# Two-stage attention block with pooled spatial gate and convolutional refinement

A Trainium2 kernel in Tile, and a series of changes to it. Each change is traced through the code, then its result is given.

`attend` walks through units of 384 queries; each unit goes through its 18 key blocks in `NG` groups of `G`. TensorE writes scores into `ps_sc`, ScalarE takes `Exp` into `pt` tiles, `add_up` sums those tiles into `u["acc"]` on VectorE and GpSimd, and `weigh` accumulates the weighted values in `u["av"]` one group later. After a unit's last group, `total` forms the softmax sum `u["l"]` in the single `ps_pj` slot, `take` copies `u["av"]` out, and `divide` and the output projections follow in later groups through `sums` and `due`. Lane generators such as `project` and `layer1` are stepped between these at a pace set by `until`. Two rows of `checks` collect sums and reciprocals, from which the kernel later tells whether the usual path was sound.

## The inputs

The reference program's inputs, by name, type and shape:

~~~text
x: float32 [4, 256, 48, 48]
L0_conv_w_qkv: float32 [1536, 256]
L0_conv_w_out: float32 [256, 512]
L0_conv_b_out: float32 [256]
L1_conv_w_h1: float32 [256, 1, 11, 3]
L1_conv_w_v1: float32 [256, 1, 3, 11]
L1_conv_w_h2: float32 [256, 1, 11, 3]
L1_conv_w_v2: float32 [256, 1, 3, 11]
L1_conv_bn_gamma: float32 [256]
L1_conv_bn_beta: float32 [256]
L1_conv_bn_mean: float32 [256]
L1_conv_bn_var: float32 [256]
L2_conv_theta_w: float32 [64, 256]
L2_conv_theta_b: float32 [64]
L2_conv_phi_w: float32 [64, 256]
L2_conv_phi_b: float32 [64]
L2_conv_g_w: float32 [64, 256]
L2_conv_g_b: float32 [64]
L2_conv_W_w: float32 [256, 64]
L2_conv_W_b: float32 [256]
L2_conv_bn_gamma: float32 [256]
L2_conv_bn_beta: float32 [256]
L3_conv_attn_w1: float32 [64, 256]
L3_conv_attn_w2: float32 [256, 64]
L3_conv_refine_w: float32 [256, 1, 3, 3]
L3_conv_refine_b: float32 [256]
~~~

## The kernel

This version passes the check below. Parts that the changes do not touch are left out, as marked.

~~~python
from contextlib import ExitStack
from itertools import chain
import concourse.bass as bass
import concourse.tile as tile
from concourse import mybir
from concourse.masks import make_identity
from concourse._compat import with_exitstack
F32 = mybir.dt.float32
AF = mybir.ActivationFunctionType
ALU = mybir.AluOpType
AX = mybir.AxisListType
P = 128
HW = 48
N = HW * HW
NK = 2
HEADS = 8
D = 64
NPAIR = HEADS // 2
JB = N // P
SL = 384
NSL = N // SL
IC = 2 * SL
NIC = N // IC
IBC = IC // P
ATT_SCALE = 10.0
GN_EPS = 1e-5
BN_EPS = 1e-5
IN_EPS = 1e-5
SLOPE = 0.01
AS = 16
GRID = 13
PAD = 6
V_BOUT, V_G1, V_B1, V_M1, V_V1, V_WB, V_G2, V_B2, V_RB = range(9)
def _taps():
    at = set()
    for a in range(11):
        for b in range(3):
            at.add((a - 5, b - 1))
            at.add((b - 1, a - 5))
            at.add((a - 5, (b - 1) - (a - 5)))
            at.add(((b - 1) - (a - 5), a - 5))
    return sorted(at)
TAPS = _taps()
def _drain(gen):
    for _ in gen:
        pass
G = 3
NG = JB // G
PAIRED = (1, 2, 3, 4)
NCH = NSL
L2C = NSL // 2
HALF = N // 2
SUM_HI = 1e25
INV_HI = 1e20
def usual_path(
    tc, x, wqkv, wout, vecs, dww, thphi_w, thphi_b, g_w, g_b, W_w, attn_w1, attn_w2, refine_w, out
):
    nc = tc.nc
    B = x.shape[0]
    ctx = ExitStack()
    cpool = ctx.enter_context(tc.tile_pool(name="const", bufs=1))
    xpool = ctx.enter_context(tc.tile_pool(name="x", bufs=1))
    small = ctx.enter_context(tc.tile_pool(name="small", bufs=2))
    ps_sc = ctx.enter_context(tc.tile_pool(name="ps_sc", bufs=3, space=bass.MemoryType.PSUM))
    ps_av = ctx.enter_context(tc.tile_pool(name="ps_av", bufs=1, space=bass.MemoryType.PSUM))
    ps_pj = ctx.enter_context(tc.tile_pool(name="ps_pj", bufs=1, space=bass.MemoryType.PSUM))
    def sc_tile():
        return ps_sc.tile([P, 2, 512], F32, tag="sc", name="sc")
    def pj_tile():
        return ps_pj.tile([P, 512], F32, tag="pj", name="pj")
    xv = x.rearrange("b (k p) n -> p k b n", p=P)
    ov = out.rearrange("b (k p) n -> p k b n", p=P)
    X = [xpool.tile([P, NK, N], F32, tag=f"x{b}", name=f"x{b}") for b in range(B)]
    def load_x(b):
        for k in range(NK):
            nc.sync.dma_start(X[b][:, k, :], xv[:, k, b, :])
    load_x(0)
    vec = cpool.tile([P, 9, NK], F32, name="vec")
    nc.scalar.dma_start(vec, vecs)
    dw = cpool.tile([P, 4, NK, 33], F32, name="dw")
    nc.scalar.dma_start(dw, dww)
    wtp = thphi_w.rearrange("(k p) o -> p k o", p=P)
    wth = cpool.tile([P, NK, D], F32, name="wth")
    nc.scalar.dma_start(wth, wtp[:, :, 0:D])
    wph = cpool.tile([P, NK, 2, D], F32, name="wph")
    for r in range(2):
        nc.scalar.dma_start(wph[:, :, r, :], wtp[:, :, D:P])
    thphib = cpool.tile([P, 2], F32, name="thphib")
    for r in (0, D):
        nc.scalar.dma_start(thphib[r : r + D, :], thphi_b)
    gw = cpool.tile([P, NK, D], F32, name="gw")
    nc.scalar.dma_start(gw, g_w.rearrange("(k p) o -> p k o", p=P))
    gb = cpool.tile([P, D], F32, name="gb")
    nc.scalar.dma_start(gb, g_b.to_broadcast([P, D]))
    Ww = cpool.tile([P, NK * P], F32, name="Ww")
    for r in (0, D):
        nc.scalar.dma_start(Ww[r : r + D, :], W_w)
    w1 = cpool.tile([P, NK, D], F32, name="w1")
    nc.scalar.dma_start(w1, attn_w1.rearrange("(k p) o -> p k o", p=P))
    w2 = cpool.tile([D, NK * P], F32, name="w2")
    nc.scalar.dma_start(w2, attn_w2)
    rfw = cpool.tile([P, NK, 9], F32, name="rfw")
    nc.scalar.dma_start(rfw, refine_w)
    wo = cpool.tile([P, NPAIR, NK * P], F32, name="wo")
    nc.scalar.dma_start(wo, wout.rearrange("(c p) o -> p c o", p=P))
    ident = cpool.tile([P, P], F32, name="ident")
    make_identity(nc, ident)
    gmat = cpool.tile([P, P], F32, name="gmat")
# ... lines 109 to 117 left out
    ones = cpool.tile([P, D], F32, name="ones")
    nc.gpsimd.memset(ones, 1.0)
    mhalf = cpool.tile([P, NK], F32, name="mhalf")
    nc.gpsimd.memset(mhalf, -0.5)
    nb1 = cpool.tile([P, NK], F32, name="nb1")
    nc.vector.tensor_scalar(nb1, vec[:, V_B1, :], -1.0, None, ALU.mult)
    NU = B * NPAIR * NCH + B * L2C
    checks = cpool.tile([P, 2, NU], F32, name="checks")
    bst = cpool.tile([P, NK, B * NSL, 6], F32, name="bst")
    def rsqrt(o, i):
        nc.gpsimd.tensor_tensor(o, i, mhalf[:, : i.shape[1]], ALU.pow)
    GN_TICKS = 8
    def gn(b, res):
        st = small.tile([P, NK, NSL, 6], F32, tag="gn_st", name="gn_st")
        for k in range(NK):
            for s in range(NSL):
                nc.vector.bn_stats(st[:, k, s, :], X[b][:, k, s * SL : (s + 1) * SL])
                if s % 2:
                    yield
        mv = small.tile([P, NK, 2], F32, tag="gn_mv", name="gn_mv")
        for k in range(NK):
            nc.vector.bn_aggr(mv[:, k, :], st[:, k].rearrange("p s f -> p (s f)"))
        yield
        ps = pj_tile()
        nc.tensor.matmul(ps[:, 0:NK], lhsT=gmat, rhs=mv[:, :, 0], start=True, stop=True)
        gm = small.tile([P, NK], F32, tag="gn_gm", name="gn_gm")
        nc.vector.tensor_copy(gm, ps[:, 0:NK])
        dev = small.tile([P, NK], F32, tag="gn_dev", name="gn_dev")
        nc.vector.tensor_sub(dev, mv[:, :, 0], gm)
        sq = small.tile([P, NK], F32, tag="gn_sq", name="gn_sq")
# ... lines 148 to 152 left out
        gv = small.tile([P, NK], F32, tag="gn_gv", name="gn_gv")
        nc.vector.tensor_scalar(gv, ps[:, 0:NK], GN_EPS, None, ALU.add)
        rs = small.tile([P, NK], F32, tag="gn_rs", name="gn_rs", bufs=6)
        rsqrt(rs, gv)
        nb = small.tile([P, NK], F32, tag="gn_nb", name="gn_nb", bufs=6)
        nc.vector.scalar_tensor_tensor(nb, gm, -1.0, rs, ALU.mult, ALU.mult)
        res["rs"], res["nb"], res["dev"] = rs, nb, dev
        yield
    main = ExitStack()
    strict = ExitStack()
    strict.enter_context(
# ... lines 164 to 171 left out
    big = keep.enter_context(tc.tile_pool(name="big", bufs=2))
    wqp = main.enter_context(tc.tile_pool(name="wq", bufs=1))
    xsp = main.enter_context(tc.tile_pool(name="xs", bufs=2))
    op = main.enter_context(tc.tile_pool(name="o", bufs=2))
    ppool = main.enter_context(tc.tile_pool(name="pt", bufs=7))
    apool = main.enter_context(tc.tile_pool(name="acc", bufs=2))
    hpool = main.enter_context(tc.tile_pool(name="half", bufs=1))
    rpool = main.enter_context(tc.tile_pool(name="rinv", bufs=1))
    lp = main.enter_context(tc.tile_pool(name="l1", bufs=1))
    def scores(u, j):
        ps = sc_tile()
        for h in range(2):
            r = slice(h * D, (h + 1) * D)
            nc.tensor.matmul(
                ps[:, h, :SL], lhsT=u["of"]["k"][r, j * P : (j + 1) * P],
                rhs=u["of"]["q"][r, u["qc"]],
                start=True, stop=True,
            )
        pt = ppool.tile([P, 2, SL], F32, tag="pt", name="pt")
        nc.scalar.activation(pt, ps[:, :, :SL], AF.Exp)
        u["pt"][j] = pt
    def value(u, j, h):
        v = u["of"]["v"]
        return v[:, j, h * D : (h + 1) * D] if v.shape[2] == P else v[:, j, :]
    def weigh(u, j):
        if j == 0:
            u["av"] = ps_av.tile([P, 512], F32, tag="av", name="av")
        pt = u["pt"].pop(j)
        for h in range(2):
            r = slice(h * D, (h + 1) * D)
            nc.tensor.matmul(
                u["av"][r, :SL], lhsT=value(u, j, h), rhs=pt[:, h, :],
                start=j == 0, stop=j == JB - 1,
            )
    def add_up(u, g):
        pts = [u["pt"][j] for j in range(g * G, (g + 1) * G)]
        half = u.pop("half", None)
        if g in PAIRED:
            u["half"] = hpool.tile([P, 2, SL], F32, tag="half", name="half")
            nc.gpsimd.tensor_add(u["half"], pts[0], pts[1])
            pts = pts[2:]
        if g == 0:
            u["acc"] = apool.tile([P, 2, SL], F32, tag="acc", name="acc")
            nc.vector.tensor_add(u["acc"], pts[0], pts[1])
            pts = pts[2:]
        if half is not None:
            nc.vector.tensor_add(u["acc"], u["acc"], half)
        for pt in pts:
            nc.vector.tensor_add(u["acc"], u["acc"], pt)
    def total(u):
        u["l"] = pj_tile()
        for h in range(2):
            nc.tensor.matmul(
                u["l"][h * D : (h + 1) * D, :SL], lhsT=ones, rhs=u["acc"][:, h, :],
                start=True, stop=True,
            )
        u["rinv"] = rpool.tile([P, SL], F32, tag="rinv", name="rinv")
        nc.vector.reciprocal(u["rinv"], u["l"][:, :SL])
        i = u["i"]
        junk = rpool.tile([P, SL], F32, tag="junk", name="junk")
        nc.scalar.activation(
            junk, u["l"][:, :SL], AF.Identity, accum_out=checks[:, 0, i : i + 1]
        )
    def take(u):
        u["araw"] = rpool.tile([P, SL], F32, tag="araw", name="araw")
        nc.scalar.copy(u["araw"], u["av"][:, :SL])
    finished = {}
    def divide(u):
        i = u["i"]
        junk = rpool.tile([P, SL], F32, tag="junk", name="junk")
        nc.vector.tensor_mul(u["o"](), u["araw"], u["rinv"])
        finished[u["b"]] = finished.get(u["b"], 0) + 1
        nc.scalar.activation(
            junk, u["rinv"], AF.Identity, accum_out=checks[:, 1, i : i + 1]
        )
    sums, due = {}, {}
    def merged(lanes):
        totals = [sum(n for _, n in lane) for lane in lanes]
        gens = [chain(*(g for g, _ in lane)) for lane in lanes]
        at = [0] * len(lanes)
        live = set(range(len(lanes)))
        while live:
            i = min(live, key=lambda i: (at[i] + 0.5) / totals[i])
            at[i] += 1
            if next(gens[i], gens) is gens:
                live.discard(i)
            else:
                yield
    def attend(phases):
        groups = []
        for units, lanes in phases:
            st = {"gen": None, "lanes": lanes, "n": len(units) * NG, "at": 0, "done": 0}
            groups += [(u, g, st) for u in units for g in range(NG)]
        prev = None
        def finish(t):
            for fn in due.pop(t, ()):
                fn()
        for t, (u, g, st) in enumerate(groups):
            for j in range(g * G, (g + 1) * G):
                scores(u, j)
            if prev is not None:
                add_up(*prev)
            if st["gen"] is None:
                lanes = [lane for lane in st["lanes"]() if lane]
                st["total"] = sum(n for lane in lanes for _, n in lane)
                st["gen"] = merged(lanes)
            st["at"] += 1
            until = -(-st["total"] * st["at"] // (st["n"] - 3))
            if t in due:
                finish(t)
            elif st["done"] < until and next(st["gen"], st) is not st:
                st["done"] += 1
            if t in sums:
                total(sums.pop(t))
            if prev is not None:
                pu, pg = prev
                for j in range(pg * G, (pg + 1) * G):
                    weigh(pu, j)
                if pg == NG - 1:
                    take(pu)
                    sums[t + 1] = pu
                    due.setdefault(t + 2, []).append(lambda pu=pu: divide(pu))
                    for i, fn in enumerate(pu["after"]):
                        due.setdefault(t + 3 + i, []).append(fn)
            while st["done"] < until and next(st["gen"], st) is not st:
                st["done"] += 1
            if st["at"] == st["n"] - 1:
                _drain(st["gen"])
            prev = (u, g)
        pu, pg = prev
        add_up(pu, pg)
        for j in range(pg * G, (pg + 1) * G):
            weigh(pu, j)
        take(pu)
        for t in sorted(due):
            finish(t)
        total(pu)
        divide(pu)
        for fn in pu["after"]:
            fn()
    wqv = wqkv.rearrange("(k p) (t c) -> p k t c", p=P, t=3)
    PAIR_TICKS = 3 * NCH + 2
    def project(b, norm, pair):
        p = pair["p"]
        w = wqp.tile([P, NK, 3, P], F32, tag="w", name="w")
        for k in range(NK):
            nc.sync.dma_start(w[:, k], wqv[:, k, :, p * P : (p + 1) * P])
        xs = {}
        def fetch(s):
            xs[s] = xsp.tile([P, NK, SL], F32, tag="xs", name="xs")
            nc.sync.dma_start(xs[s], xv[:, :, b, s * SL : (s + 1) * SL])
        def normed(s):
            for k in range(NK):
                nc.vector.tensor_scalar(
                    xs[s][:, k, :], xs[s][:, k, :], norm["rs"][:, k : k + 1],
                    norm["nb"][:, k : k + 1], ALU.mult, ALU.add,
                )
        fetch(0)
        q = big.tile([P, N], F32, tag="q", name="q")
        kk = big.tile([P, N], F32, tag="k", name="k")
        v = big.tile([P, JB, P], F32, tag="v", name="v")
        pair["q"], pair["k"], pair["v"] = q, kk, v
        ss = small.tile([P, 2, NSL], F32, tag="ss", name="ss")
        yield
        normed(0)
        for s in range(NCH):
            cols = slice(s * SL, (s + 1) * SL)
            if s + 1 < NCH:
                fetch(s + 1)
            for t, to in ((0, q), (1, kk)):
                ps = pj_tile()
                for k in range(NK):
                    nc.tensor.matmul(
                        ps[:, :SL], lhsT=w[:, k, t, :], rhs=xs[s][:, k, :],
                        start=k == 0, stop=k == NK - 1,
                    )
                nc.vector.tensor_copy(to[:, cols], ps[:, :SL])
                nc.scalar.activation(
                    ps[:, :SL], ps[:, :SL], AF.Square, accum_out=ss[:, t, s : s + 1]
                )
                yield
            ps = pj_tile()
            for i in range(SL // P):
                for k in range(NK):
                    nc.tensor.matmul(
                        ps[:, i * P : (i + 1) * P], lhsT=xs[s][:, k, i * P : (i + 1) * P],
                        rhs=w[:, k, 2, :], start=k == 0, stop=k == NK - 1,
                    )
            j0 = s * (SL // P)
            nc.scalar.copy(
                v[:, j0 : j0 + SL // P, :].rearrange("p j d -> p (j d)"), ps[:, :SL]
            )
            if s + 1 < NCH:
                normed(s + 1)
            yield
        n2 = small.tile([P, 2], F32, tag="n2", name="n2")
        nc.vector.tensor_reduce(n2, ss, AX.X, ALU.add)
        nc.vector.tensor_scalar(n2, n2, 1e-24, None, ALU.max)
        rn = small.tile([P, 2], F32, tag="rn", name="rn")
        rsqrt(rn, n2)
        sc = small.tile([P, 1], F32, tag="qsc", name="qsc")
# ... lines 373 to 376 left out
    OUT_PROJS = NPAIR * NCH * NK
    def until(cond):
        while not cond():
            yield
    def out_proj(b, p, c, o):
        cols = slice(c * SL, (c + 1) * SL)
        def one(k):
# ... lines 384 to 386 left out
            )
            xs = X[b][:, k, cols]
            if p == 0:
                nc.vector.scalar_tensor_tensor(
                    xs, ps[:, :SL], vec[:, V_BOUT, k : k + 1], xs, ALU.add, ALU.add
                )
            else:
                nc.vector.tensor_add(xs, ps[:, :SL], xs)
            projected[b] = projected.get(b, 0) + 1
        return one
    def l0_unit(b, p, c, pair, i):
        u = {"pt": {}, "i": i, "qc": slice(c * SL, (c + 1) * SL), "b": ("l0", b)}
        hold = {}
        def o_tile():
            hold["o"] = op.tile([P, SL], F32, tag="o", name="o")
            return hold["o"]
        u["o"] = o_tile
        u["after"] = [
            (lambda k=k: out_proj(b, p, c, hold["o"])(k)) for k in range(NK)
        ]
        u["of"] = pair
        return u
    grid = lp.tile([P, NK, GRID * GRID], F32, name="grid")
    nc.gpsimd.memset(grid, 0.0)
# ... lines 411 to 426 left out
    inv1 = lp.tile([P, NK], F32, name="inv1")
    v1 = lp.tile([P, NK], F32, name="v1")
# ... lines 429 to 431 left out
    TAPS_A_TICK = 3
    L1_TICKS = 2 * 8 + -(-len(TAPS) // TAPS_A_TICK) + 1 + 3
    def layer1(b, k, norm):
        xb = X[b][:, k, :].rearrange("p (r c) -> p r c", c=HW)
        pd = lp.tile([P, AS + 2 * PAD, AS + 2 * PAD], F32, tag="pd", name="pd")
        nc.gpsimd.memset(pd, 0.0)
        for half in range(2):
            r0, nr = ((0, 25), (22, 26))[half]
            t1f = lp.tile([P, 26 * HW], F32, tag="t1", name="t1")
            t1 = t1f.rearrange("p (r c) -> p r c", c=HW)
            t2 = lp.tile([P, 26, HW + 1], F32, tag="t2", name="t2")
            xr = xb[:, r0 : r0 + nr]
            nc.vector.tensor_max(t1[:, :nr, 0:47], xr[:, :, 0:47], xr[:, :, 1:48])
            nc.scalar.copy(t1[:, :nr, 47:48], xr[:, :, 47:48])
            yield
            nc.vector.tensor_max(t2[:, :nr, 2:49], t1[:, :nr, 0:47], t1[:, :nr, 1:48])
            nc.scalar.copy(t2[:, :nr, 1:2], t1[:, :nr, 0:1])
            yield
            nc.vector.tensor_max(
                t1[:, 0 : nr - 1, :], t2[:, 0 : nr - 1, 1:49], t2[:, 1:nr, 1:49]
            )
            if half:
                nc.scalar.copy(t1[:, nr - 1, :], t2[:, nr - 1, 1:49])
            yield
            if half == 0:
                nc.vector.tensor_max(t2[:, 2:25, 1:49], t1[:, 0:23, :], t1[:, 1:24, :])
                nc.scalar.copy(t2[:, 1, 1:49], t1[:, 0, :])
            else:
                nc.vector.tensor_max(t2[:, 0:25, 1:49], t1[:, 0:25, :], t1[:, 1:26, :])
            yield
            r = 1 - half
            nc.scalar.activation(
                t2[:, r:25, 1:49], t2[:, r:25, 1:49], AF.Identity,
                bias=norm["nb"][:, k : k + 1], scale=norm["rs"][:, k : k + 1],
            )
            nc.scalar.copy(t2[:, r:25, 0:1], t2[:, r:25, 2:3])
            if half == 0:
                nc.scalar.copy(t2[:, 0, :], t2[:, 2, :])
            yield
            tf = lp.tile([P, 26 * HW], F32, tag="t1", name="tf")
# ... lines 472 to 483 left out
            )
            p0 = PAD + half * h2
            nc.scalar.mul(pd[:, p0 : p0 + h2, PAD : PAD + AS], ta[:, 0:h2], 1.0 / 64.0)
            yield
        acc = lp.tile([P, AS, AS], F32, tag="l1acc", name="l1acc")
        for i, (dr, dc) in enumerate(TAPS):
# ... lines 490 to 492 left out
            if i == 0:
                nc.vector.tensor_scalar(acc, src, w, None, ALU.mult)
            else:
                nc.vector.scalar_tensor_tensor(acc, src, w, acc, ALU.mult, ALU.add)
            if i % TAPS_A_TICK == TAPS_A_TICK - 1 or i == len(TAPS) - 1:
                yield
        gate = lp.tile([P, AS, AS], F32, tag="gate", name="gate")
        nc.vector.tensor_scalar(
            acc, acc, vec[:, V_M1, k : k + 1], inv1[:, k : k + 1], ALU.subtract, ALU.mult
        )
        nc.scalar.activation(gate, acc, AF.Exp, bias=nb1[:, k : k + 1], scale=-1.0)
        nc.vector.tensor_scalar(gate, gate, 1.0, None, ALU.add)
        nc.vector.reciprocal(gate, gate)
        nc.vector.tensor_scalar(acc, gate, norm["nb"][:, k : k + 1], None, ALU.mult)
        nc.vector.tensor_scalar(
            gate, gate, norm["rs"][:, k : k + 1], 1.0, ALU.mult, ALU.add
# ... lines 509 to 511 left out
        up = gate.unsqueeze(3).to_broadcast([P, AS, AS, 3])
        up2 = acc.unsqueeze(3).to_broadcast([P, AS, AS, 3])
        for i in range(3):
            nc.gpsimd.tensor_mul(xg[:, :, i], xg[:, :, i], up)
            yield
        for i in range(3):
            nc.vector.tensor_add(xg[:, :, i], xg[:, :, i], up2)
    L2_TICKS = 3 * NCH + 1
    def project2(b, norm, s2):
        kd = big.tile([P, N], F32, tag="k", name="kd")
        qv = big.tile([P, N], F32, tag="q", name="qv")
        qd = qv[:, 0:HALF]
        v = qv[:, HALF:N].rearrange("p (j d) -> p j d", d=D)
        s2["k"], s2["q"], s2["v"] = kd, qd, v
        xs = {}
        def normed(s):
            xs[s] = xsp.tile([P, NK, SL], F32, tag="xs", name="xs")
            for k in range(NK):
                nc.vector.tensor_scalar(
                    xs[s][:, k, :], X[b][:, k, s * SL : (s + 1) * SL],
                    norm["rs"][:, k : k + 1], norm["nb"][:, k : k + 1], ALU.mult, ALU.add,
                )
        normed(0)
        yield
        for s in range(NCH):
            cols = slice(s * SL, (s + 1) * SL)
            if s + 1 < NCH:
                normed(s + 1)
            ps = pj_tile()
            for k in range(NK):
                nc.tensor.matmul(
                    ps[:, :SL], lhsT=wph[:, k].rearrange("p r d -> p (r d)"),
                    rhs=xs[s][:, k, :], start=k == 0, stop=k == NK - 1,
                )
            nc.vector.tensor_scalar(kd[:, cols], ps[:, :SL], thphib[:, 1:2], None, ALU.add)
# ... lines 547 to 551 left out
            for k in range(NK):
                nc.tensor.matmul(
                    ps[r, :SL], lhsT=wth[:, k, :], rhs=xs[s][:, k, :],
                    start=k == 0, stop=k == NK - 1,
                )
# ... lines 557 to 563 left out
            for i in range(nj):
                for k in range(NK):
                    nc.tensor.matmul(
                        ps[:, i * D : (i + 1) * D], lhsT=xs[s][:, k, i * P : (i + 1) * P],
                        rhs=gw[:, k, :], start=k == 0, stop=k == NK - 1,
                    )
# ... lines 570 to 575 left out
    Y = {}
    def y_of(b):
        if b // 2 not in Y:
            Y[b // 2] = big.tile([P, 2, HALF], F32, tag="v", name="y")
        return Y[b // 2][:, b % 2, :]
    def w_mul(b, k, s):
        r = slice(D * (s // L2C), D * (s // L2C) + D)
        c = s % L2C
        ps = pj_tile()
        nc.tensor.matmul(
            ps[:, :SL], lhsT=Ww[r, k * P : (k + 1) * P],
            rhs=y_of(b)[r, c * SL : (c + 1) * SL], start=True, stop=True,
        )
        return ps
    W_TICKS = NK * NSL
    def w_stats(b):
        for k in range(NK):
            for s in range(NSL):
                ps = w_mul(b, k, s)
                nc.vector.bn_stats(bst[:, k, b * NSL + s, :], ps[:, :SL])
                yield
    def l2_unit(b, c, s2, i):
        return {
            "pt": {}, "i": i, "qc": slice(c * SL, (c + 1) * SL), "of": s2, "after": [],
            "b": ("l2", b),
            "o": lambda: y_of(b)[:, c * SL : (c + 1) * SL],
        }
# ... lines 603 to 609 left out
    for b in range(B):
        for p in range(NPAIR):
            units = []
            for c in range(NCH):
                units.append(l0_unit(b, p, c, pairs[b][p], i))
                i += 1
# ... lines 616 to 669 left out
    lp = l3.enter_context(tc.tile_pool(name="l3", bufs=1))
    wk = l3.enter_context(tc.tile_pool(name="l3w", bufs=2))
    ok = lp.tile([P, 2, NU], F32, name="ok")
    nc.vector.tensor_scalar(ok[:, 0, :], checks[:, 0, :], SUM_HI, None, ALU.is_le)
    nc.vector.tensor_scalar(ok[:, 1, :], checks[:, 1, :], INV_HI, None, ALU.is_le)
    okm = lp.tile([P, 1], F32, name="okm")
# ... lines 676 to 678 left out
    sound = lp.tile([1, 1], mybir.dt.int32, name="sound")
    nc.vector.tensor_scalar(sound, ps[0:1, 0:1], P - 0.5, None, ALU.is_ge)
    mv2 = lp.tile([P, NK, 2], F32, name="mv2")
    for k in range(NK):
        nc.vector.bn_aggr(mv2[:, k, :], bst[:, k].rearrange("p s f -> p (s f)"))
    sc2 = lp.tile([P, NK], F32, name="sc2")
    var2 = lp.tile([P, NK], F32, name="var2")
# ... lines 686 to 688 left out
    bi2 = lp.tile([P, NK], F32, name="bi2")
# ... lines 690 to 693 left out
    diag = lp.tile([P, NK, 9, P], F32, name="diag")
# ... lines 695 to 698 left out
    NPAD = 3
    pads = [lp.tile([P, W2, W2], F32, tag=f"pad{i}", name=f"pad{i}") for i in range(NPAD)]
# ... lines 701 to 704 left out
    def pad_of(b, k):
        return pads[(b * NK + k) % NPAD]
    PRE_TICKS = NK * NSL + GN_TICKS + 2
    def before_conv(b):
        for k in range(NK):
            for s in range(NSL):
                tmp = wk.tile([P, SL], F32, tag="tmp", name="tmp")
# ... lines 712 to 721 left out
        pm = small.tile([P, NK], F32, tag="pm", name="pm")
# ... lines 723 to 729 left out
        hl = small.tile([D, 2], F32, tag="hl", name="hl")
# ... lines 731 to 741 left out
        ga = small.tile([P, NK], F32, tag="ga", name="ga")
        nc.scalar.activation(ga, ps[:, 0:NK], AF.Sigmoid)
        rsa = small.tile([P, NK], F32, tag="rsa", name="rsa")
        nc.vector.tensor_mul(rsa, norm["rs"], ga)
        nba = small.tile([P, NK], F32, tag="nba", name="nba")
# ... lines 747 to 754 left out
    RS = SL // HW
    def conv(b, k):
        pad = pad_of(b, k)
        z = wk.tile([P, N], F32, tag="z", name="z")
        st = small.tile([P, NSL, 6], F32, tag="in_st", name="in_st")
# ... lines 760 to 780 left out
        mv = small.tile([P, 2], F32, tag="in_mv", name="in_mv")
        nc.vector.bn_aggr(mv, st.rearrange("p s f -> p (s f)"))
        ve = small.tile([P, 1], F32, tag="in_ve", name="in_ve")
        nc.vector.tensor_scalar(ve, mv[:, 1:2], IN_EPS, None, ALU.add)
        ri = small.tile([P, 1], F32, tag="in_ri", name="in_ri")
# ... lines 786 to 822 left out
):
    nc = tc.nc
    B = x.shape[0]
    cpool = ctx.enter_context(tc.tile_pool(name="g_const", bufs=1))
    xpool = ctx.enter_context(tc.tile_pool(name="g_x", bufs=1))
    small = ctx.enter_context(tc.tile_pool(name="g_small", bufs=2))
    ps_sc = ctx.enter_context(tc.tile_pool(name="g_ps_sc", bufs=2, space=bass.MemoryType.PSUM))
    ps_av = ctx.enter_context(tc.tile_pool(name="g_ps_av", bufs=1, space=bass.MemoryType.PSUM))
    ps_pj = ctx.enter_context(tc.tile_pool(name="g_ps_pj", bufs=2, space=bass.MemoryType.PSUM))
    def sc_tile():
        return ps_sc.tile([P, 2, 512], F32, tag="sc", name="sc")
    def pj_tile():
        return ps_pj.tile([P, 512], F32, tag="pj", name="pj")
    xv = x.rearrange("b (k p) n -> p k b n", p=P)
    ov = out.rearrange("b (k p) n -> p k b n", p=P)
    X = [xpool.tile([P, NK, N], F32, tag=f"x{b}", name=f"x{b}") for b in range(B)]
    def load_x(b):
        for k in range(NK):
            nc.sync.dma_start(X[b][:, k, :], xv[:, k, b, :])
    load_x(0)
    vec = cpool.tile([P, 9, NK], F32, name="vec")
    nc.scalar.dma_start(vec, vecs)
    dw = cpool.tile([P, 4, NK, 33], F32, name="dw")
    nc.scalar.dma_start(dw, dww)
    thphi = cpool.tile([P, NK, P], F32, name="thphi")
    nc.scalar.dma_start(thphi, thphi_w.rearrange("(k p) o -> p k o", p=P))
    thphib = cpool.tile([D, 2], F32, name="thphib")
    nc.scalar.dma_start(thphib, thphi_b)
    gw = cpool.tile([P, NK, D], F32, name="gw")
    nc.scalar.dma_start(gw, g_w.rearrange("(k p) o -> p k o", p=P))
    gb = cpool.tile([P, D], F32, name="gb")
    nc.scalar.dma_start(gb, g_b.to_broadcast([P, D]))
    Ww = cpool.tile([P, NK * P], F32, name="Ww")
    for r in (0, D):
        nc.scalar.dma_start(Ww[r : r + D, :], W_w)
    w1 = cpool.tile([P, NK, D], F32, name="w1")
    nc.scalar.dma_start(w1, attn_w1.rearrange("(k p) o -> p k o", p=P))
    w2 = cpool.tile([D, NK * P], F32, name="w2")
    nc.scalar.dma_start(w2, attn_w2)
    rfw = cpool.tile([P, NK, 9], F32, name="rfw")
    nc.scalar.dma_start(rfw, refine_w)
    ident = cpool.tile([P, P], F32, name="ident")
    make_identity(nc, ident)
    gmat = cpool.tile([P, P], F32, name="gmat")
# ... lines 867 to 875 left out
    mhalf = cpool.tile([P, NK], F32, name="mhalf")
    nc.gpsimd.memset(mhalf, -0.5)
    def rsqrt(o, i):
        nc.gpsimd.tensor_tensor(o, i, mhalf[:, : i.shape[1]], ALU.pow)
    GN_TICKS = 8
    def gn(b, res):
        st = small.tile([P, NK, NSL, 6], F32, tag="gn_st", name="gn_st")
# ... lines 883 to 887 left out
        mv = small.tile([P, NK, 2], F32, tag="gn_mv", name="gn_mv")
# ... lines 889 to 893 left out
        gm = small.tile([P, NK], F32, tag="gn_gm", name="gn_gm")
        nc.vector.tensor_copy(gm, ps[:, 0:NK])
        dev = small.tile([P, NK], F32, tag="gn_dev", name="gn_dev")
        nc.vector.tensor_sub(dev, mv[:, :, 0], gm)
        sq = small.tile([P, NK], F32, tag="gn_sq", name="gn_sq")
# ... lines 899 to 903 left out
        gv = small.tile([P, NK], F32, tag="gn_gv", name="gn_gv")
        nc.vector.tensor_scalar(gv, ps[:, 0:NK], GN_EPS, None, ALU.add)
        rs = small.tile([P, NK], F32, tag="gn_rs", name="gn_rs")
        rsqrt(rs, gv)
        nb = small.tile([P, NK], F32, tag="gn_nb", name="gn_nb")
# ... lines 909 to 911 left out
    def normed(b, res, pool):
        xn = pool.tile([P, NK, N], F32, tag="xn", name="xn")
        for k in range(NK):
            nc.vector.tensor_scalar(
                xn[:, k, :], X[b][:, k, :], res["rs"][:, k : k + 1], res["nb"][:, k : k + 1],
                ALU.mult, ALU.add,
            )
        res["xn"] = xn
    MAX_TICKS = JB + 2
    def row_max(u):
        q, k = u["q"], u["k"]
        nc.gpsimd.memset(q[D : D + 1, :], 0.0)
        mx = small.tile([P, IBC, 3], F32, tag="mx", name="mx")
# ... lines 925 to 935 left out
        nm = small.tile([P, IBC], F32, tag="nm", name="nm")
# ... lines 937 to 948 left out
    def attend(units, pools):
        ppool, rpool = pools
        def scores(u, j):
            ps = sc_tile()
            for h in range(2):
                nc.tensor.matmul(
                    ps[:, h, :SL], lhsT=u["k"][:, j * P : (j + 1) * P],
                    rhs=u["q"][:, h * SL : (h + 1) * SL], start=True, stop=True,
                )
            pt = ppool.tile([P, 2, SL], F32, tag="pt", name="pt")
            nc.scalar.activation(pt, ps[:, :, :SL], AF.Exp)
            u["pt"][j] = pt
        def weigh(u, j):
            if j == 0:
                u["av"] = ps_av.tile([P, 2, 512], F32, tag="av", name="av")
            v0 = u["v0"]
            pt = u["pt"].pop(j)
            for h in range(2):
                nc.tensor.matmul(
                    u["av"][:, h, :SL], lhsT=u["v"][:, j, v0 : v0 + P], rhs=pt[:, h, :],
                    start=j == 0, stop=j == JB - 1,
                )
        def divide(u):
            r = u["odd"] * D
            s = D - r
            rinv = rpool.tile([P, 2, SL], F32, tag="rinv", name="rinv")
            nc.vector.reciprocal(rinv[r : r + D], u["av"][s : s + D, :, :SL])
            nc.vector.tensor_mul(
                u["o"].rearrange("p (h s) -> p h s", h=2), u["av"][r : r + D, :, :SL],
                rinv[r : r + D],
            )
# ... lines 980 to 1001 left out
    with ExitStack() as l0:
        wp = l0.enter_context(tc.tile_pool(name="g_l0w", bufs=1))
        xnp = l0.enter_context(tc.tile_pool(name="g_l0xn", bufs=1))
        vp = l0.enter_context(tc.tile_pool(name="g_l0v", bufs=2))
        kp = l0.enter_context(tc.tile_pool(name="g_l0k", bufs=3))
        qp = l0.enter_context(tc.tile_pool(name="g_l0q", bufs=2))
        op = l0.enter_context(tc.tile_pool(name="g_l0o", bufs=1))
        ppool = l0.enter_context(tc.tile_pool(name="g_l0p", bufs=3))
        wq = wp.tile([P, NK, 3 * HEADS * D], F32, name="wq")
# ... lines 1011 to 1018 left out
        wo = wp.tile([P, NPAIR, NK * P], F32, name="wo")
        nc.sync.dma_start(wo, wout.rearrange("(c p) o -> p c o", p=P))
        PAIR_TICKS = 2 * NSL + 1 + 5
        def project(norm, pair):
            xn, p = norm["xn"], pair["p"]
            pair["kh"] = []
            for h in range(2):
                kh = kp.tile([D + 1, N], F32, tag="kh", name="kh")
                nc.gpsimd.memset(kh[D : D + 1, :], 1.0)
                pair["kh"].append(kh)
            qr = op.tile([P, N], F32, tag="qr", name="qr")
            pair["qr"] = qr
            ss = small.tile([P, 2, NSL], F32, tag="ss", name="ss")
# ... lines 1032 to 1052 left out
            n2 = small.tile([P, 2], F32, tag="n2", name="n2")
            nc.vector.tensor_reduce(n2, ss, AX.X, ALU.add)
            nc.vector.tensor_scalar(n2, n2, 1e-24, None, ALU.max)
            rn = small.tile([P, 2], F32, tag="rn", name="rn")
            rsqrt(rn, n2)
            sc = small.tile([P, 1], F32, tag="qsc", name="qsc")
# ... lines 1059 to 1063 left out
            v = vp.tile([P, JB, 3 * D], F32, tag="v", name="v")
# ... lines 1065 to 1083 left out
        def l0_unit(b, pair, norm, h, c):
            cols = slice(c * IC, (c + 1) * IC)
            u = {"odd": h, "v0": h * D, "pt": {}}
            def prep(u):
                first = h == 0 and c == 0
                def gen():
# ... lines 1090 to 1094 left out
                    q = qp.tile([D + 1, IC], F32, tag="q", name="q")
# ... lines 1096 to 1098 left out
                    if "o" not in pair:
                        pair["o"] = op.tile([P, N], F32, tag="o", name="o")
# ... lines 1101 to 1134 left out
            def fill(i=i):
                if i and units[i - 1]["at"][2] == 1:
                    b, pair, _, c = units[i - 1]["at"]
                    yield out_proj(b, pair, c), 4
                b, pair, h, c = units[i]["at"]
                if pair["p"] == NPAIR - 1 and h == 1 and c == 1 and b + 1 < B:
                    yield gn(b + 1, norms[b + 1]), GN_TICKS
# ... lines 1142 to 1146 left out
    ypool = ctx.enter_context(tc.tile_pool(name="g_y", bufs=1))
    y = ypool.tile([P, (B + 1) // 2, N], F32, name="y")
    bst = ypool.tile([P, NK, B * NSL, 6], F32, name="bst")
    with ExitStack() as l12:
        lp = l12.enter_context(tc.tile_pool(name="g_l1", bufs=1))
        xnp = l12.enter_context(tc.tile_pool(name="g_l2xn", bufs=1))
        vp = l12.enter_context(tc.tile_pool(name="g_l2v", bufs=2))
        kp = l12.enter_context(tc.tile_pool(name="g_l2k", bufs=2))
        qp = l12.enter_context(tc.tile_pool(name="g_l2q", bufs=NIC + 1))
        op = l12.enter_context(tc.tile_pool(name="g_l2o", bufs=1))
        ppool = l12.enter_context(tc.tile_pool(name="g_l2p", bufs=3))
        grid = lp.tile([P, NK, GRID * GRID], F32, name="grid")
# ... lines 1159 to 1175 left out
        inv1 = lp.tile([P, NK], F32, name="inv1")
        v1 = lp.tile([P, NK], F32, name="v1")
# ... lines 1178 to 1181 left out
        def layer1(b, k, norm):
            xb = X[b][:, k, :].rearrange("p (r c) -> p r c", c=HW)
            t1f = lp.tile([P, 3 * 49 * AS], F32, tag="t1", name="t1")
            t1 = t1f[:, :N].rearrange("p (r c) -> p r c", c=HW)
            t2 = lp.tile([P, HW + 1, HW + 1], F32, tag="t2", name="t2")
# ... lines 1187 to 1205 left out
            tf = lp.tile([P, 3 * 49 * AS], F32, tag="t1", name="tf")
# ... lines 1207 to 1219 left out
            pd = lp.tile([P, AS + 2 * PAD, AS + 2 * PAD], F32, tag="pd", name="pd")
# ... lines 1221 to 1223 left out
            acc = lp.tile([P, AS, AS], F32, tag="acc", name="acc")
# ... lines 1225 to 1234 left out
            gate = lp.tile([P, AS, AS], F32, tag="gate", name="gate")
# ... lines 1236 to 1239 left out
            t = lp.tile([P, 3 * 49 * AS], F32, tag="t1", name="t")
# ... lines 1241 to 1253 left out
        def project2(norm, s2):
            xn = norm["xn"]
            kh = kp.tile([D + 1, N], F32, tag="kh2", name="kh2")
            nc.gpsimd.memset(kh[D : D + 1, :], 1.0)
            qs = [qp.tile([D + 1, IC], F32, tag="q2", name="q2") for _ in range(NIC)]
# ... lines 1259 to 1276 left out
            v = vp.tile([P, JB, P], F32, tag="v2", name="v2")
# ... lines 1278 to 1295 left out
        def y_of(b):
            r = (b % 2) * D
            return y[r : r + D, b // 2, :]
        def w_mul(b, k, s):
            r = (b % 2) * D
            ps = pj_tile()
            nc.tensor.matmul(
                ps[:, :SL], lhsT=Ww[r : r + D, k * P : (k + 1) * P],
                rhs=y_of(b)[:, s * SL : (s + 1) * SL], start=True, stop=True,
            )
            return ps
        def w_stats(b):
            for k in range(NK):
                for s in range(NSL):
                    ps = w_mul(b, k, s)
                    nc.vector.bn_stats(bst[:, k, b * NSL + s, :], ps[:, :SL])
                    yield
        def l2_unit(b, s2, norm, c):
            u = {"odd": s2["odd"], "v0": 0, "pt": {}}
            def prep(u):
                def gen():
                    if c == 0:
                        normed(b, norm, xnp)
                        yield from project2(norm, s2)
                    u["q"], u["k"] = s2["q"][c], s2["k"]
                    u["v"] = s2["v"]
                    u["o"] = y_of(b)[:, c * IC : (c + 1) * IC]
                    yield from row_max(u)
                return gen(), MAX_TICKS + (c == 0) * L2_TICKS
# ... lines 1325 to 1333 left out
                def fill(b=b, c=c):
                    if c == 0 and b > 0:
                        yield w_stats(b - 1), NK * NSL
                    if b + 1 < B:
                        if c == 0:
                            yield gn(b + 1, norms1[b + 1]), GN_TICKS
                            yield layer1(b + 1, 0, norms1[b + 1]), L1_TICKS
                        if c == 1:
                            yield layer1(b + 1, 1, norms1[b + 1]), L1_TICKS
                            yield gn(b + 1, norms2[b + 1]), GN_TICKS
# ... lines 1344 to 1350 left out
    with ExitStack() as l3:
        lp = l3.enter_context(tc.tile_pool(name="g_l3", bufs=1))
        wk = l3.enter_context(tc.tile_pool(name="g_l3w", bufs=2))
        mv2 = lp.tile([P, NK, 2], F32, name="mv2")
        for k in range(NK):
            nc.vector.bn_aggr(mv2[:, k, :], bst[:, k].rearrange("p s f -> p (s f)"))
        sc2 = lp.tile([P, NK], F32, name="sc2")
        var2 = lp.tile([P, NK], F32, name="var2")
# ... lines 1359 to 1361 left out
        bi2 = lp.tile([P, NK], F32, name="bi2")
# ... lines 1363 to 1366 left out
        diag = lp.tile([P, NK, 9, P], F32, name="diag")
# ... lines 1368 to 1371 left out
        pads = [
            [lp.tile([P, W2, W2], F32, tag=f"pad{i}{k}", name=f"pad{i}{k}") for k in range(NK)]
# ... lines 1374 to 1380 left out
        PRE_TICKS = NK * NSL + GN_TICKS + 2
        def before_conv(b):
            for k in range(NK):
                tmp = wk.tile([P, N], F32, tag="tmp", name="tmp")
# ... lines 1385 to 1395 left out
            pm = small.tile([P, NK], F32, tag="pm", name="pm")
# ... lines 1397 to 1403 left out
            hl = small.tile([D, 2], F32, tag="hl", name="hl")
# ... lines 1405 to 1415 left out
            ga = small.tile([P, NK], F32, tag="ga", name="ga")
            nc.scalar.activation(ga, ps[:, 0:NK], AF.Sigmoid)
            rsa = small.tile([P, NK], F32, tag="rsa", name="rsa")
            nc.vector.tensor_mul(rsa, norm["rs"], ga)
            nba = small.tile([P, NK], F32, tag="nba", name="nba")
# ... lines 1421 to 1428 left out
        RS = SL // HW
        def conv(b, k):
            pad = pads[b % 2][k]
            z = wk.tile([P, N], F32, tag="z", name="z")
            st = small.tile([P, NSL, 6], F32, tag="in_st", name="in_st")
# ... lines 1434 to 1454 left out
            mv = small.tile([P, 2], F32, tag="in_mv", name="in_mv")
            nc.vector.bn_aggr(mv, st.rearrange("p s f -> p (s f)"))
            ve = small.tile([P, 1], F32, tag="in_ve", name="in_ve")
            nc.vector.tensor_scalar(ve, mv[:, 1:2], IN_EPS, None, ALU.add)
            ri = small.tile([P, 1], F32, tag="in_ri", name="in_ri")
# ... lines 1460 to 1473 left out
def kernel_body(tc, *args):
    sound = usual_path(tc, *args)
    with tc.If(sound == 0):
        general_path(tc, *args)
_OUT = ((4, 256, 48, 48), "float32")
# ... lines 1479 to 1481 left out
    def per_channel(a):
        a = a.reshape(a.shape[:-1] + (NK, P))
        return c(np.moveaxis(a, -1, 0))
    def taps(w):
        return w.reshape(256, -1).T
# ... lines 1487 to 1511 left out
def kernel(**inputs):
# ... lines 1513 to 1518 left out
    for name, a in layout({k: _np.asarray(v) for k, v in inputs.items()}).items():
        arrays[f"in_{name}_dram"] = a
        args.append(
            nc.dram_tensor(
# ... lines 1523 to 1527 left out
    args.append(
        nc.dram_tensor(
# ... lines 1530 to 1537 left out
~~~

## The check

Each version is built for the chip and then run in the instruction-level simulator with its race detector on. The run must end, and the outputs must be finite and agree with the reference within bounds. A version can fail by a data race (a PSUM bank conflict among them), a semaphore race, a deadlock, NaN or inf, wrong values, a read of memory that it has not written, or a refusal by the build. The simulator fills memory that was never written with NaN and refuses most reads of bytes that still belong to an earlier tile. Tile gives a tile its slot at its first write; tiles of one tag take their slots in the order in which the code first writes them, while other ready work may be reordered; a deadlock over slots is found when the kernel is built.

## Change 1, to the kernel above

~~~diff
--- before.py
+++ after.py
@@ -227,6 +227,8 @@
             )
         u["rinv"] = rpool.tile([P, SL], F32, tag="rinv", name="rinv")
         nc.vector.reciprocal(u["rinv"], u["l"][:, :SL])
+    finished = {}
+    def divide(u):
         i = u["i"]
         junk = rpool.tile([P, SL], F32, tag="junk", name="junk")
         nc.scalar.activation(
~~~

The change inserts a finished line and a def divide(u) header after the reciprocal in total, so the activation over u["l"] sits under that header, with the later definitions left in place. Two things are to be checked: whether every column of checks[:, 0, :] is written before ok is computed from it, and whether u["l"] has no reader left when the next pj tile takes its slot.

`total` now ends at `nc.vector.reciprocal(u["rinv"], u["l"][:, :SL])`. The lines from `i = u["i"]` to the activation with `accum_out=checks[:, 0, i : i + 1]` have become the body of a first `divide`. After `take` the code runs `finished = {}` and `def divide(u):` again, which rebinds the name. `attend` is called after both definitions, so `lambda pu=pu: divide(pu)` and the closing `divide(pu)` reach the second body, whose only write to the tile is `checks[:, 1, i : i + 1]`. The first body is never entered.

Each row of `checks` has `NU` = 4·4·6 + 4·3 = 108 columns. Row 0 has lost the write that filled it, yet `nc.vector.tensor_scalar(ok[:, 0, :], checks[:, 0, :], SUM_HI, None, ALU.is_le)` reads all 108 columns on every partition. This is a read of memory that was never written.

`u["l"]` is touched by two matmuls and the reciprocal, and by nothing later. Its slot is released after the reciprocal, so the next pj tile finds no reader left. That place holds; the read of `checks` does not.

Verdict: it reads memory that it has not written, or goes out of bounds.

Result: the version read memory that it had not written, or went out of bounds.

~~~text
RuntimeError: Attempt to read data for sbuf tensor checks_121 (id: 27) accessed memory that's uninitialized
~~~

## Change 2, to the kernel above

~~~diff
--- before.py
+++ after.py
@@ -44,9 +44,9 @@
 def _drain(gen):
     for _ in gen:
         pass
-G = 3
+G = 2
 NG = JB // G
-PAIRED = (1, 2, 3, 4)
+PAIRED = (1, 3, 5, 7)
 NCH = NSL
 L2C = NSL // 2
 HALF = N // 2
~~~

The change sets G to 2, which makes NG nine, and sets PAIRED to groups 1, 3, 5 and 7. Two things are to be checked: whether add_up brings every pt tile of a unit into u["acc"] exactly once before total reads it, and whether the lanes, paced by st["n"] and NG in attend, still finish their work before the units that need it.

Group 0 forms `u["acc"]` from `pts[0]` and `pts[1]`, and `pts[2:]` is then empty. Groups 1, 3, 5 and 7 put both of their tiles into `u["half"]`. Groups 2, 4, 6 and 8 pop that half, add it, and then add their own two tiles. This gives 2 + 4·4 = 18 tiles, each once, and group 8 leaves no half pending. `add_up` takes a group before `weigh` pops its tiles, and `total` comes after the last `weigh`, so `u["acc"]` is complete when it is read. Two groups of two tiles occupy four of the seven `pt` slots.

A six-unit phase now has `st["n"]` = 54. `until` reaches `st["total"]` by `st["at"]` = 51, and `_drain` runs at 53, while the next phase's first `scores` come after 54. `NG` enters the pace only through `st["n"]`, so the lanes are empty before the next phase reads their results. After its last `weigh`, a unit needs one group for `total`, one for `divide` and two for its projections: four, inside the nine of the following unit. `rinv` and `araw` are therefore free again in time.

Verdict: it passes the check.

Result: the version passed the check.

## Change 3, to the kernel above

~~~diff
--- before.py
+++ after.py
@@ -205,19 +205,19 @@
             )
     def add_up(u, g):
         pts = [u["pt"][j] for j in range(g * G, (g + 1) * G)]
-        half = u.pop("half", None)
+        if g == 0:
+            u["acc"] = apool.tile([P, 2, SL], F32, tag="acc", name="acc")
+            nc.vector.tensor_add(u["acc"], pts[0], pts[1])
+            return
+        if u.get("half") is not None:
+            nc.vector.tensor_add(u["acc"], u["acc"], u["half"])
+            u["half"] = None
         if g in PAIRED:
             u["half"] = hpool.tile([P, 2, SL], F32, tag="half", name="half")
             nc.gpsimd.tensor_add(u["half"], pts[0], pts[1])
-            pts = pts[2:]
-        if g == 0:
-            u["acc"] = apool.tile([P, 2, SL], F32, tag="acc", name="acc")
-            nc.vector.tensor_add(u["acc"], pts[0], pts[1])
-            pts = pts[2:]
-        if half is not None:
-            nc.vector.tensor_add(u["acc"], u["acc"], half)
-        for pt in pts:
-            nc.vector.tensor_add(u["acc"], u["acc"], pt)
+        else:
+            for pt in pts:
+                nc.vector.tensor_add(u["acc"], u["acc"], pt)
     def total(u):
         u["l"] = pj_tile()
         for h in range(2):
~~~

The change rewrites add_up with an early return for group 0, an addition of the stored u["half"] before the next is made, and an else branch for unpaired groups. Two things are to be checked: whether u["half"] is read before the next half tile takes the single hpool slot, and whether each of the three pt tiles in every group enters u["acc"] exactly once.

`hpool` has one slot. Group 1 finds no `u["half"]` and makes one. Groups 2, 3 and 4 first issue `nc.vector.tensor_add(u["acc"], u["acc"], u["half"])` and only then create the next tile for GpSimd, and group 5 reads the half of group 4. Four halves are made and each is read once; the slot passes on after VectorE's read, so this place holds.

`G` is 3, so `pts` has three tiles. Group 0 adds `pts[0]` and `pts[1]` and meets `return`, which leaves out j = 2. Groups 1 to 4 are in `PAIRED`: the half takes two tiles and the `else` loop is skipped, which leaves out j = 5, 8, 11 and 14. Group 5 adds all three. `u["acc"]` receives 2 + 4·2 + 3 = 13 of 18 tiles, short by 640 of 2304 keys.

`weigh` still multiplies all 18 tiles into `u["av"]`. `total` therefore gives a sum that is too small, `u["rinv"]` is too large, and `divide` scales every attention output up, by 18/13 where the weights are even. The run ends with finite but wrong values.

Verdict: it gives wrong values.

Result: the version gave wrong values.

~~~text
output 0 (4, 256, 48, 48): relative error 1.377e-01 (under 2e-2 is asked for); farthest at (2, 116, 7, 42): 58.34455871582031 for 15.414467811584473
~~~
